# A change to a kernel

A Trainium2 kernel in raw Bass. Each change is traced through the code before it is run; then its result is given, and at the end why.

## The inputs

The reference program's inputs, by name, type and shape:

~~~text
dense_ctx: float32 [2048, 16]
ids: int32 [2048, 16]
tbl_0: float32 [1000, 256]
tbl_1: float32 [1000, 256]
tbl_2: float32 [1250, 256]
tbl_3: float32 [12500, 256]
tbl_4: float32 [1000, 256]
tbl_5: float32 [1250, 256]
tbl_6: float32 [1250, 256]
tbl_7: float32 [1000, 256]
tbl_8: float32 [1000, 256]
tbl_9: float32 [12500, 256]
tbl_10: float32 [1000, 256]
tbl_11: float32 [1000, 256]
tbl_12: float32 [12500, 256]
tbl_13: float32 [12500, 256]
tbl_14: float32 [12500, 256]
tbl_15: float32 [1000, 256]
W_top1: float32 [64, 512]
b_top1: float32 [512]
W_top2: float32 [512, 256]
b_top2: float32 [256]
W_top3: float32 [256, 1]
L0_rec_Ws: float32 [3, 16, 256]
L0_rec_bs: float32 [3, 16]
~~~

## The kernel

This version passes the check below. Lines that stand in the diff are not repeated here, as marked.

~~~python
# ... lines 1 to 7 stand in the diff
NB = B // P
NC = E // P
FB = 4
NK = F // FB
COLS = F * P
BANK = FB * P
PIECE = FB * BANK
# ... lines 15 to 33 stand in the diff
def turn(t, k, c):
    return NK * NC * t + NC * block_order(t).index(k) + c + 1
def pair(t, f, g, c):
    return NP * t + PAIRS.index((f, g, c)) + 1
# ... lines 38 to 61 stand in the diff
    ctx = ExitStack()
    with ctx:
        def sb(name, shape, dt=f32):
            return ctx.enter_context(nc.sbuf_tensor(name, shape, dt))
        def sem(name):
            return ctx.enter_context(nc.semaphore(name))
        gathered = sb("gathered", [P, 2, F, E])
        xt = sb("xt", [P, 2, NC, COLS])
        squares = sb("squares", [P, NC, COLS])
# ... lines 71 to 91 stand in the diff
        bt2 = sb("bt2", [P, 2])
        h1 = sb("h1", [P, 4, WIDE])
# ... lines 94 to 107 stand in the diff
        pair_done = sem("pair_done")
        first_inner_ready = sem("first_inner_ready")
        inner_ready = sem("inner_ready")
        inner_done = sem("inner_done")
        squares_ready = sem("squares_ready")
# ... lines 113 to 139 stand in the diff
            return ap.rearrange("p (f b) -> p f b", f=FB).unsqueeze(2).to_broadcast([P, FB, FB, P])
        def over_f(ap):
            return ap.rearrange("p (g b) -> p g b", g=FB).unsqueeze(1).to_broadcast([P, FB, FB, P])
        def piece(ap):
            return ap.rearrange("p (f g b) -> p f g b", f=FB, g=FB)
        def inner_product(engine, t, d, k0):
            x = xt[:, t % 2, :, :].rearrange("p c (k n) -> p c k n", k=NK)[:, :, k0:, :]
            n = P * (FB - d)
            into = inner[:, :, k0:, min(d, 2) - 1, :]
            into = into[:, :, :, 2 * P:3 * P] if d == 3 else into[:, :, :, 0:n]
            return engine.tensor_tensor(into, x[:, :, :, 0:n], x[:, :, :, P * d:P * d + n], ALU.mult)
        @block.gpsimd
        def _(pool):
            pool.wait_ge(idx_loaded, 16)
            def gather(t):
                for k in block_order(t):
                    if t >= 2:
                        pool.wait_ge(block_done, turn(t - 2, k, NC - 1))
                    for f in range(FB * k, FB * (k + 1)):
                        pool.indirect_dma_start(
                            out=gathered[:, t % 2, f, :], out_offset=None, in_=tables[f],
                            in_offset=bass.IndirectOffsetOnAxis(ap=idx[:, F * t + f:F * t + f + 1].bitcast(u32),
                                                                axis=0),
                        ).then_inc(rows_loaded[t % 2][k], 16)
            def inner_products(t):
                pool.wait_ge(xt_ready, NK * NC * (t + 1))
                pool.wait_ge(inner_done, t)
                for d in range(1, FB):
                    inner_product(nc.gpsimd, t, d, 0).then_inc(inner_ready, 1)
            for t in range(3):
                gather(t)
            for t in range(1, NB):
                inner_products(t)
                if t + 2 < NB:
                    gather(t + 2)
        @block.sync
        def _(sp):
# ... lines 177 to 210 stand in the diff
                f, g, c = PAIRS[n]
                dve.wait_ge(xt_ready, max(turn(t, f, c), turn(t, g, c)))
                if NP * t + n >= RING:
                    dve.wait_ge(pair_done, NP * t + n - RING + 1)
                nc.vector.tensor_tensor(piece(prods[:, (NP * t + n) % RING, :]), over_f(x_bank(g, c)[:, :]),
# ... lines 216 to 242 stand in the diff
            def evacuate(t, k, c):
                act.wait_ge(block_done, turn(t, k, c))
                if t >= 2 and k == 0 and c == 0:
                    act.wait_ge(pair_ready, NP * (t - 1))
                    act.wait_ge(inner_ready, (FB - 1) * (t - 2))
                if t >= 1 and k == 0 and c == 0:
                    act.wait_ge(u_done, t)
                nc.scalar.activation(columns(t, k, c), x_bank(k, c)[:, :], ACT.Copy).then_inc(xt_ready, 1)
            def square(t):
                if t:
                    act.wait_ge(squares_done, t)
                for c in range(NC):
                    nc.scalar.activation(squares[:, c, :], xt[:, t % 2, c, :], ACT.Square).then_inc(squares_ready, 1)
            def clip(t, group):
                n = clipped(t, group) - 1
                if group == "squares":
                    act.wait_ge(squares_done, t + 1)
                elif group == "inner":
                    act.wait_ge(inner_done, t + 1)
                else:
                    act.wait_ge(pair_done, NP * t + 4 * ("ABC".index(group) + 1))
                if n >= RELUS:
                    act.wait_ge(added, n - RELUS + 1)
                width = {"squares": 2 * P, "inner": 3 * P}.get(group, BANK)
                bank = ps_misc if group in ("squares", "inner") else ps_pairs
                once = group == "squares"
# ... lines 269 to 300 stand in the diff
                    done = nc.scalar.activation(y[0:1, 0:width], bank[0:1, 0:width], ACT.Copy)
                done.then_inc(top_ready, 1)
# ... lines 303 to 359 stand in the diff
        def _(pe):
            pe.wait_ge(ident_loaded, 16)
            def transposes(t, k, c):
                r = t % 2
                pe.wait_ge(rows_loaded[r][k], 16 * FB * (t // 2 + 1))
                if k == 2:
                    pe.wait_ge(xt_ready, turn(t, 0, c))
                elif k == 3:
                    pe.wait_ge(pair_ready, pair(t, 0, 1, c))
                elif t:
                    pe.wait_ge(pair_ready, pair(t - 1, k + 1, k + 2, c))
                for i in range(FB):
                    last = nc.tensor.transpose(x_bank(k, c)[:, P * i:P * (i + 1)],
                                               gathered[:, r, FB * k + i, P * c:P * (c + 1)], ident[:])
                last.then_inc(block_done, 1)
            def misc_free(t, what):
                if what == "u":
                    if t:
                        pe.wait_ge(clip_ready, clipped(t - 1, "inner"))
                elif what == "squares":
                    pe.wait_ge(u_ready, t + 1)
                else:
                    pe.wait_ge(clip_ready, clipped(t, "squares"))
            def contract(t, n):
                part, group = n // 2 % 2, n // 4
                c = n % NC
                pe.wait_ge(pair_ready, NP * t + n + 1)
                if n % 4 == 0 and (t or group):
                    pe.wait_ge(clip_ready, clipped(t, "ABC"[group - 1]) if group else clipped(t - 1, "C"))
                for q in range(FB):
                    last = nc.tensor.matmul(ps_pairs[ROWS * q:ROWS * (q + 1), :], w0_sb[:, part, c, :],
                                            prods[:, (NP * t + n) % RING, BANK * q:BANK * (q + 1)],
                                            start=(part == c == 0), stop=(part == 1 and c == NC - 1))
                last.then_inc(pair_done, 1)
            def contract_squares(t):
                misc_free(t, "squares")
                for c in range(NC):
                    pe.wait_ge(squares_ready, NC * t + c + 1)
                    for part in range(2):
                        for q in range(FB):
                            f = FB * q + 2 * part
                            last = nc.tensor.matmul(ps_misc[ROWS * q:ROWS * (q + 1), 0:2 * P], w0_sb[:, part, c, :],
                                                    squares[:, c, P * f:P * (f + 2)],
                                                    start=(part == c == 0), stop=(part == 1 and c == NC - 1))
                last.then_inc(squares_done, 1)
# ... lines 405 to 411 stand in the diff
                else:
                    pe.wait_ge(first_inner_ready, FB - 1)
                for part in range(2):
                    for c in range(NC):
                        for q in range(FB):
                            last = nc.tensor.matmul(ps_misc[ROWS * q:ROWS * (q + 1), 0:3 * P], w0_sb[:, part, c, :],
                                                    inner[:, c, q, part, :],
                                                    start=(part == c == 0), stop=(part == 1 and c == NC - 1))
                last.then_inc(inner_done, 1)
# ... lines 421 to 589 stand in the diff
    import numpy as np
    import concourse.bacc as bacc
    from concourse import mybir as mb
    from concourse.bass_utils import run_bass_kernel_spmd
    f4 = np.float32
    get = lambda n: np.asarray(inputs[n])
    Ws, bs = get("L0_rec_Ws"), get("L0_rec_bs")
    wt = Ws.reshape(L, O, NC, P).transpose(3, 2, 0, 1)
# ... lines 598 to 634 stand in the diff
        "b_top2": np.ascontiguousarray(get("b_top2").reshape(2, P).T),
    }
    nc = bacc.Bacc("TRN2", target_bir_lowering=False, num_devices=1)
    aps = [nc.dram_tensor(f"in_{n}", a.shape, mb.dt.from_np(a.dtype), kind="ExternalInput").ap()
           for n, a in arrays.items()]
    out = nc.dram_tensor("out_y", (NB, P), mb.dt.float32, kind="ExternalOutput").ap()
    tower(nc, aps[:F], *aps[F:], out)
    r = run_bass_kernel_spmd(nc, [{f"in_{n}": a for n, a in arrays.items()}], core_ids=[0])
    return np.asarray(r.results[0]["out_y"]).reshape(B, 1)
~~~

## The check

Each version is built for the chip and then run in the instruction-level simulator with its race detector on. The run must end, and the outputs must be finite and agree with the reference within bounds. A version can fail by a data race, a semaphore race, a deadlock, NaN or inf, wrong values, a read of memory that it has not written, or a refusal by the build. The simulator fills memory that was never written with NaN and refuses most reads of bytes that still belong to an earlier tile.

## Change 1, to the kernel above

~~~diff
--- before.py
+++ after.py
@@ -1,7 +1,6 @@
 import concourse.bass as bass
 from concourse import mybir
 from contextlib import ExitStack
-from itertools import chain
 B, F, E, L, O = 2048, 16, 256, 3, 16
 DENSE, H1, H2 = 16, 512, 256
 P = 128
@@ -15,19 +14,20 @@
 ROWS = 2 * O
 FF = F * F
 LAST = NB - 1
-STEPS = NB + 1
 PAIRS = [(f, g, c) for f, g in ((0, 1), (0, 2), (1, 2), (0, 3), (1, 3), (2, 3)) for c in range(NC)]
 NP = len(PAIRS)
-RING = 4
-ZRING = 2
-NZ = NK
+RING = 5
+ZRING = 3
+HALF = O // 2
+NZ = 4
+LAYER_AFTER = (2, 3, 8, 10)
+NIN = L * O + DENSE
 GROUPS = ["A", "squares", "B", "inner", "C"]
 NG = len(GROUPS)
 RELUS = 2
-CHUNKS = [(0, 4), (4, 4), (8, 4), (12, 2), (14, 1), (15, 1)]
+CHUNKS = [(0, 4), (4, 4), (8, 4), (12, 2), (14, 2)]
 NCHUNK = len(CHUNKS)
-NJOBS = 7
-SHARE = 3
+NJOBS = 8
 WIDE = 4 * P
 def block_order(t):
     return (0, 1, 2, 3) if t == 0 else (0, 2, 1, 3)
@@ -38,24 +38,13 @@
 def clipped(t, group):
     return NG * t + GROUPS.index(group) + 1
 def top_jobs(t):
-    size = [1] * 4 + [4] * 2 + [2]
     jobs = []
-    for n, (first, tiles) in enumerate(CHUNKS):
-        start = first + tiles + 2
-        if tiles == 4:
-            jobs += [(n, j, size[j]) for j in range(NJOBS) if t == min(NB, start + max(0, j - 3))]
-        elif t == start and t < STEPS + 1:
-            jobs += [(n, j, size[j]) for j in range(NJOBS)]
+    for n, (first, tiles) in enumerate(CHUNKS[:-1]):
+        start = first + tiles + 1 if n < NCHUNK - 2 else NB
+        jobs += [(n, j) for j in range(NJOBS) if t == min(NB, start + max(0, j - 4))]
     return jobs
-def moves(s):
-    z0 = [(0, O, s)] if s < NB else []
-    z1 = [(ROWS * q + O, O, s - 1) for q in range(1, FB)] if 1 <= s <= NB else []
-    z2 = [(ROWS * q, O, s - 2) for q in range(1, FB)] if 2 <= s <= NB else []
-    return z0 + z1 + z2
-def moved(s):
-    return 16 * sum(len(moves(i)) for i in range(s + 1))
-def tower(nc, tables, ids, dense, w0, wu, bias0, bias12, identity, pick0, pick12, select, w_top1, w_top2, w_top3,
-          b_top1, b_top2, out):
+def tower(nc, tables, ids, dense, w0, wu, bias0, bias12, identity, pick0, w_top1, w_top2, w_top3, b_top1, b_top2,
+          out):
     f32, i32, u32 = mybir.dt.float32, mybir.dt.int32, mybir.dt.uint32
     ALU = mybir.AluOpType
     ACT = mybir.ActivationFunctionType
@@ -71,21 +60,19 @@
         prods = sb("prods", [P, RING, PIECE])
         inner = sb("inner", [P, NC, NK, 2, 3 * P])
         relus = sb("relus", [P, RELUS, BANK])
-        u_sb = sb("u_sb", [P, 2, BANK])
+        u_sb = sb("u_sb", [P, 2, L - 1, O, F])
         zprods = sb("zprods", [P, ZRING, PIECE])
-        zs = sb("zs", [P, 2, P])
-        ztop = sb("ztop", [P, NB, P])
+        zt = sb("zt", [P, NB, NIN])
+        ztop = sb("ztop", [NIN, WIDE])
         idx = sb("idx", [P, NB * F], i32)
         w0_sb = sb("w0_sb", [P, 2, NC, ROWS])
-        wu_sb = sb("wu_sb", [P, 2, NC, ROWS])
+        wu_sb = sb("wu_sb", [P, NC, ROWS])
         bias0_sb = sb("bias0_sb", [P, 1])
         bias0x2 = sb("bias0x2", [P, 1])
-        bias12_sb = sb("bias12_sb", [P, 1])
+        bias12_sb = sb("bias12_sb", [P, 2 * O])
         ident = sb("ident", [P, P])
-        pick0_sb = sb("pick0_sb", [P, ROWS])
-        pick12_sb = sb("pick12_sb", [P, ROWS])
-        select_sb = sb("select_sb", [P, F, P])
-        wt1 = sb("wt1", [P, 2, H1])
+        pick0_sb = sb("pick0_sb", [P, O])
+        wt1 = sb("wt1", [NIN, H1])
         wt2 = sb("wt2", [P, 4, H2])
         wt3 = sb("wt3", [P, 2, ROWS])
         bt1 = sb("bt1", [P, 4])
@@ -94,14 +81,13 @@
         h2 = sb("h2", [P, 2, WIDE])
         y = sb("y", [1, WIDE])
         ps = [ctx.enter_context(nc.psum_tensor(f"ps{i}", [P, BANK], f32)) for i in range(8)]
-        ps_x, ps_pairs, ps_misc, ps_z, ps_sum = ps[0:4], ps[4], ps[5], ps[6], ps[7]
+        ps_x, ps_pairs, ps_misc, ps_z = ps[0:4], ps[4], ps[5], ps[6:8]
         idx_loaded = sem("idx_loaded")
         ident_loaded = sem("ident_loaded")
         consts_loaded = sem("consts_loaded")
         top_loaded = sem("top_loaded")
         rows_loaded = [[sem(f"rows_loaded{r}{k}") for k in range(NK)] for r in range(2)]
         bias_ready = sem("bias_ready")
-        sum_cleared = sem("sum_cleared")
         block_done = sem("block_done")
         xt_ready = sem("xt_ready")
         pair_ready = sem("pair_ready")
@@ -113,27 +99,21 @@
         squares_done = sem("squares_done")
         clip_ready = sem("clip_ready")
         added = sem("added")
-        zs_ready = sem("zs_ready")
         u_done = sem("u_done")
         u_ready = sem("u_ready")
-        cleared = sem("cleared")
         dense_loaded = sem("dense_loaded")
-        z_moved = sem("z_moved")
-        z_done = sem("z_done")
         zprods_ready = sem("zprods_ready")
-        zclip_ready = sem("zclip_ready")
-        zadded = sem("zadded")
+        zsummed = sem("zsummed")
+        z1_ready = sem("z1_ready")
         top_done = sem("top_done")
         top_ready = sem("top_ready")
         stored = sem("stored")
         block = ctx.enter_context(nc.Block())
-        NCONST, NTOP = 7, 5
+        NCONST, NTOP = 5, 5
         def x_bank(k, c):
             return ps_x[c if k % 2 == 0 else NC + c]
-        def z_bank(s, i):
-            return ps_z if i == 0 or s < NB - 1 else ps_x[i - 1]
         def top_bank(n, j):
-            return (ps_misc, ps_pairs, *ps_x, ps_z)[j] if n == NCHUNK - 1 else ps_misc
+            return (ps_misc, *ps_x, ps_misc, ps_pairs, ps_misc)[j] if n >= NCHUNK - 2 else ps_misc
         def columns(t, k, c):
             return xt[:, t % 2, c, BANK * k:BANK * (k + 1)]
         def over_g(ap):
@@ -177,34 +157,22 @@
             sp.dma_start(idx[:], ids).then_inc(idx_loaded, 16)
             sp.dma_start(ident[:], identity).then_inc(ident_loaded, 16)
             for dst, src in ((w0_sb[:], w0), (wu_sb[:], wu), (bias0_sb[:], bias0), (bias12_sb[:], bias12),
-                             (pick0_sb[:], pick0), (pick12_sb[:], pick12), (select_sb[:], select)):
+                             (pick0_sb[:], pick0)):
                 sp.dma_start(dst, src).then_inc(consts_loaded, 16)
-            sp.wait_ge(cleared, 1)
-            sp.dma_start(ztop[O:ROWS, :, :], dense).then_inc(dense_loaded, 16)
+            sp.dma_start(zt[:, :, L * O:NIN], dense).then_inc(dense_loaded, 16)
             for dst, src in ((wt1[:], w_top1), (wt2[:], w_top2), (wt3[:], w_top3), (bt1[:], b_top1),
                              (bt2[:], b_top2)):
                 sp.dma_start(dst, src).then_inc(top_loaded, 16)
-            def move_z(s):
-                sp.wait_ge(zs_ready, s + 1)
-                for row, rows, t in moves(s):
-                    sp.dma_start(ztop[row:row + rows, t, :], zs[row:row + rows, s % 2, :]).then_inc(z_moved, 16)
             def store(n):
                 first, tiles = CHUNKS[n]
                 sp.wait_ge(top_ready, NJOBS * (n + 1))
                 sp.dma_start(out[first:first + tiles, :].rearrange("a p -> (a p)").unsqueeze(0),
                              y[:, 0:P * tiles]).then_inc(stored, 16)
-            for t in range(NB + 2):
-                if t:
-                    move_z(t - 1)
-                for n, j, _ in top_jobs(t):
-                    if j == NJOBS - 1:
-                        store(n)
-            store(NCHUNK - 1)
+            for n in range(NCHUNK):
+                store(n)
             sp.wait_ge(stored, 16 * NCHUNK)
         @block.vector
         def _(dve):
-            nc.vector.memset(ps_sum[:, 0:P], 0.0).then_inc(sum_cleared, 1)
-            nc.vector.memset(ztop[:, LAST, :], 0.0).then_inc(cleared, 1)
             dve.wait_ge(consts_loaded, 16 * NCONST)
             nc.vector.tensor_tensor(bias0x2[:], bias0_sb[:], bias0_sb[:], ALU.add).then_inc(bias_ready, 1)
             def product(t, n):
@@ -216,27 +184,31 @@
                                         over_g(columns(t, f, c)), ALU.mult).then_inc(pair_ready, 1)
             def layer_product(s, i):
                 n = NZ * s + i
-                dve.wait_ge(u_ready, s + 1)
-                dve.wait_ge(z_done, n + 1)
+                layer, half = i // 2, i % 2
+                if layer == 0:
+                    dve.wait_ge(u_ready, s + 1)
+                    dve.wait_ge(added, NG * (s + 1))
+                else:
+                    dve.wait_ge(z1_ready, s + 1)
                 if n >= ZRING:
-                    dve.wait_ge(zadded, n - ZRING + 1)
-                nc.vector.tensor_tensor(piece(zprods[:, n % ZRING, :]), over_f(z_bank(s, i)[:, :]),
-                                        over_g(u_sb[:, s % 2, :]), ALU.mult).then_inc(zprods_ready, 1)
+                    dve.wait_ge(zsummed, n - ZRING + 1)
+                z = ps_z[s % 2][:, O * layer:O * (layer + 1)]
+                u = u_sb[:, s % 2, layer, HALF * half:HALF * (half + 1), :]
+                into = zprods[:, n % ZRING, :].rearrange("p (o g f) -> p o g f", o=HALF, g=F)
+                nc.vector.tensor_tensor(into, z.unsqueeze(1).unsqueeze(3).to_broadcast([P, HALF, F, F]),
+                                        u.unsqueeze(2).to_broadcast([P, HALF, F, F]),
+                                        ALU.mult).then_inc(zprods_ready, 1)
             for t in range(NB):
-                for i in range(NZ):
-                    product(t, 2 * i)
-                    product(t, 2 * i + 1)
-                    if t:
-                        layer_product(t - 1, i)
-                if t == 0:
-                    dve.wait_ge(xt_ready, NK * NC)
-                    for d in range(1, FB):
-                        inner_product(nc.vector, 0, d, 0).then_inc(first_inner_ready, 1)
-                for n in range(2 * NZ, NP):
+                for n in range(NP):
+                    if t == 0 and n == 2 * NZ:
+                        dve.wait_ge(xt_ready, NK * NC)
+                        for d in range(1, FB):
+                            inner_product(nc.vector, 0, d, 0).then_inc(first_inner_ready, 1)
                     product(t, n)
-            for s in (NB - 1, NB):
-                for i in range(NZ):
-                    layer_product(s, i)
+                    if t and n in LAYER_AFTER:
+                        layer_product(t - 1, LAYER_AFTER.index(n))
+            for i in range(NZ):
+                layer_product(LAST, i)
         @block.scalar
         def _(act):
             act.wait_ge(bias_ready, 1)
@@ -269,32 +241,37 @@
                 nc.scalar.activation(relus[:, n % RELUS, 0:width], bank[:, 0:width], ACT.Relu,
                                      bias=(bias0_sb if once else bias0x2)[:, 0:1],
                                      scale=1.0 if once else 2.0).then_inc(clip_ready, 1)
-            def keep_sums(s):
-                act.wait_ge(sum_cleared, 1)
-                act.wait_ge(added, NG * min(s + 1, NB))
-                if s:
-                    act.wait_ge(zadded, NZ * s)
-                if s >= 2:
-                    act.wait_ge(z_moved, moved(s - 1))
-                nc.scalar.activation(zs[:, s % 2, :], ps_sum[:, 0:P], ACT.Copy).then_inc(zs_ready, 1)
             def keep_u(s):
                 act.wait_ge(u_done, s + 1)
                 if s >= 2:
                     act.wait_ge(zprods_ready, NZ * (s - 1))
-                nc.scalar.activation(u_sb[:, s % 2, :], ps_misc[:, :], ACT.Copy).then_inc(u_ready, 1)
-            def layer_clip(s, i):
+                nc.scalar.activation(u_sb[:, s % 2, :, :, :], ps_misc[:, :].rearrange("p (f l o) -> p l o f", f=F, l=2),
+                                     ACT.Copy).then_inc(u_ready, 1)
+            def layer_sum(s, i):
                 n = NZ * s + i
+                layer, half = i // 2, i % 2
                 act.wait_ge(zprods_ready, n + 1)
-                z = zprods[:, n % ZRING, :]
-                nc.scalar.activation(z, z, ACT.Relu, bias=bias12_sb[:, 0:1]).then_inc(zclip_ready, 1)
+                for m in range(HALF):
+                    o = O * layer + HALF * half + m
+                    z = zprods[:, n % ZRING, FF * m:FF * (m + 1)]
+                    last = nc.scalar.activation(z, z, ACT.Relu, bias=bias12_sb[:, o:o + 1],
+                                                accum_out=zt[:, s, O + o:O + o + 1])
+                last.then_inc(zsummed, 1)
+            def keep_z(s):
+                act.wait_ge(zsummed, NZ * s + 2)
+                nc.scalar.activation(ps_z[s % 2][:, O:2 * O], zt[:, s, O:2 * O], ACT.Copy)
+                nc.scalar.activation(zt[:, s, 0:O], ps_z[s % 2][:, 0:O], ACT.Copy).then_inc(z1_ready, 1)
             def top(n, j):
                 act.wait_ge(top_done, NJOBS * n + j + 1)
                 bank, width = top_bank(n, j), P * CHUNKS[n][1]
-                if j < 4:
-                    done = nc.scalar.activation(h1[:, j, 0:width], bank[:, 0:width], ACT.Relu, bias=bt1[:, j:j + 1])
-                elif j < 6:
-                    done = nc.scalar.activation(h2[:, j - 4, 0:width], bank[:, 0:width], ACT.Relu,
-                                                bias=bt2[:, j - 4:j - 3])
+                if j == 0:
+                    done = nc.scalar.activation(ztop[:, 0:width], bank[0:NIN, 0:width], ACT.Copy)
+                elif j < 5:
+                    done = nc.scalar.activation(h1[:, j - 1, 0:width], bank[:, 0:width], ACT.Relu,
+                                                bias=bt1[:, j - 1:j])
+                elif j < 7:
+                    done = nc.scalar.activation(h2[:, j - 5, 0:width], bank[:, 0:width], ACT.Relu,
+                                                bias=bt2[:, j - 5:j - 4])
                 else:
                     if n:
                         act.wait_ge(stored, 16 * n)
@@ -303,57 +280,50 @@
             for k in range(3):
                 for c in range(NC):
                     evacuate(0, k, c)
-            for t in range(NB + 2):
-                steady, steps = t < NB, t >= 1
-                if 1 <= t <= NB:
+            for t in range(NB):
+                steps, more, jobs = t >= 1, t + 1 < NB, top_jobs(t)
+                if steps:
+                    evacuate(t, 1, 1)
                     clip(t - 1, "C")
-                if 1 <= t < NB:
-                    evacuate(t, 1, 1)
-                if steps:
-                    keep_sums(t - 1)
-                if t == NB:
-                    keep_u(t)
-                if t >= NB:
-                    for i in range(NZ):
-                        layer_clip(t - 1, i)
-                        for n, j, _ in top_jobs(t)[SHARE * i:SHARE * (i + 1)]:
-                            top(n, j)
-                    continue
                 evacuate(t, 3, 0)
                 evacuate(t, 3, 1)
-                if steps:
-                    layer_clip(t - 1, 0)
+                if t >= 2:
+                    layer_sum(t - 2, 3)
                 keep_u(t)
                 square(t)
+                if steps:
+                    layer_sum(t - 1, 0)
                 clip(t, "A")
                 if steps:
-                    layer_clip(t - 1, 1)
+                    layer_sum(t - 1, 1)
+                    keep_z(t - 1)
                 clip(t, "squares")
-                jobs = top_jobs(t)
-                first_layer = len(jobs) == 4
                 if jobs:
                     act.wait_ge(top_loaded, 16 * NTOP)
-                if first_layer:
-                    top(*jobs[0][:2])
-                    top(*jobs[1][:2])
-                if t + 1 < NB:
+                early = 3 if len(jobs) > 1 else 0
+                for n, j in jobs[:early]:
+                    top(n, j)
+                if more:
                     for k in (0, 2):
                         for c in range(NC):
                             evacuate(t + 1, k, c)
-                if steps:
-                    layer_clip(t - 1, 2)
-                if first_layer:
-                    top(*jobs[2][:2])
-                    top(*jobs[3][:2])
-                elif jobs:
-                    top(*jobs[0][:2])
+                for n, j in jobs[early:]:
+                    top(n, j)
                 clip(t, "B")
                 if steps:
-                    layer_clip(t - 1, 3)
+                    layer_sum(t - 1, 2)
                 clip(t, "inner")
-                if t + 1 < NB:
+                if more:
                     evacuate(t + 1, 1, 0)
-            keep_sums(NB + 1)
+            clip(LAST, "C")
+            layer_sum(LAST - 1, 3)
+            for n, j in top_jobs(NB):
+                top(n, j)
+            layer_sum(LAST, 0)
+            layer_sum(LAST, 1)
+            keep_z(LAST)
+            layer_sum(LAST, 2)
+            layer_sum(LAST, 3)
             for j in range(NJOBS):
                 top(NCHUNK - 1, j)
         @block.tensor
@@ -405,7 +375,7 @@
             def contract_inner(t):
                 misc_free(t, "inner")
                 if top_jobs(t):
-                    n, j, _ = top_jobs(t)[-1]
+                    n, j = top_jobs(t)[-1]
                     pe.wait_ge(top_ready, NJOBS * n + j + 1)
                 if t:
                     pe.wait_ge(inner_ready, (FB - 1) * t)
@@ -421,169 +391,105 @@
             def add_sums(t, group):
                 n = clipped(t, group) - 1
                 pe.wait_ge(clip_ready, n + 1)
-                if group == "A" and t:
-                    pe.wait_ge(zs_ready, t)
+                if group == "A" and t >= 2:
+                    pe.wait_ge(zprods_ready, NZ * (t - 1))
                 count = {"squares": 2, "inner": 3}.get(group, FB)
                 for i in range(count):
-                    last = nc.tensor.matmul(ps_sum[0:ROWS, 0:P], pick0_sb[:], relus[:, n % RELUS, P * i:P * (i + 1)],
+                    last = nc.tensor.matmul(ps_z[t % 2][:, 0:O], relus[:, n % RELUS, P * i:P * (i + 1)], pick0_sb[:],
                                             start=(group == "A" and i == 0), stop=(group == "C" and i == count - 1))
-                    if i == count - 1:
-                        last.then_inc(added, 1)
-                    yield
-            def repeat_z(s, i):
-                if i == 0:
-                    pe.wait_ge(zs_ready, s + 1)
-                if NZ * s + i:
-                    pe.wait_ge(zprods_ready, NZ * s + (i if s < NB - 1 else 0))
-                if s == NB - 1 and i:
-                    pe.wait_ge(pair_ready, NP * NB)
-                for g in range(FB):
-                    last = nc.tensor.matmul(z_bank(s, i)[:, P * g:P * (g + 1)], select_sb[:, FB * i + g, :],
-                                            zs[:, s % 2, :], start=(g == 0), stop=(g == FB - 1),
-                                            skip_group_check=True)
-                last.then_inc(z_done, 1)
-            def add_layer(s, i, *sums):
-                n = NZ * s + i
-                pe.wait_ge(zclip_ready, n + 1)
-                beside = chain(*sums)
-                for m in range(F):
-                    x = F * i + m
-                    q = 1 + x % 3
-                    last = nc.tensor.matmul(ps_sum[ROWS * q:ROWS * (q + 1), 0:P], pick12_sb[:],
-                                            zprods[:, n % ZRING, P * m:P * (m + 1)],
-                                            start=(x < 3), stop=(x >= FB * F - 3))
-                    if q == 3:
-                        next(beside, None)
-                last.then_inc(zadded, 1)
-                for _ in beside:
-                    pass
+                last.then_inc(added, 1)
             def make_u(s):
                 misc_free(s, "u")
-                if s < NB:
-                    pe.wait_ge(xt_ready, NK * NC * (s + 1))
-                halves = [h for h in range(2) if 0 <= s - h < NB]
-                for h in halves:
+                pe.wait_ge(xt_ready, NK * NC * (s + 1))
+                for f in range(F):
                     for c in range(NC):
-                        for j in range(NK):
-                            last = nc.tensor.matmul(ps_misc[ROWS * j:ROWS * (j + 1), :], wu_sb[:, h, c, :],
-                                                    columns(s - h, j, c), start=(h == halves[0] and c == 0),
-                                                    stop=(h == halves[-1] and c == NC - 1))
+                        last = nc.tensor.matmul(ps_misc[:, ROWS * f:ROWS * (f + 1)],
+                                                xt[:, s % 2, c, P * f:P * (f + 1)], wu_sb[:, c, :],
+                                                start=(c == 0), stop=(c == NC - 1))
                 last.then_inc(u_done, 1)
-            def top(n, j, part=None):
+            def top(n, j, parts=None):
                 first, tiles = CHUNKS[n]
                 bank, width = top_bank(n, j), P * tiles
-                last_chunk = n == NCHUNK - 1
-                if part in (None, 0) and not last_chunk:
-                    if NJOBS * n + j:
+                if parts is None or 0 in parts:
+                    if n < NCHUNK - 2:
+                        if NJOBS * n + j:
+                            pe.wait_ge(top_ready, NJOBS * n + j)
+                        t = first + tiles + 1 + max(0, j - 4)
+                        pe.wait_ge(clip_ready, clipped(t, "squares") if t < NB else clipped(LAST, "inner"))
+                    elif j < 2:
                         pe.wait_ge(top_ready, NJOBS * n + j)
-                    if j == 0:
-                        pe.wait_ge(top_loaded, 16 * NTOP)
-                        pe.wait_ge(dense_loaded, 16)
-                        pe.wait_ge(z_moved, moved(first + tiles + 1))
-                    t = first + tiles + 2 + (max(0, j - 3) if tiles == 4 else 0)
-                    if t < NB:
-                        pe.wait_ge(clip_ready, clipped(t, "squares"))
-                if j < 4:
-                    rows = slice(P * j, P * (j + 1))
-                    done = nc.tensor.matmul(bank[:, 0:width], wt1[:, 0, rows],
-                                            ztop[:, first:first + tiles, :].rearrange("p a b -> p (a b)"),
-                                            start=True, stop=not last_chunk)
-                    if last_chunk:
-                        done = nc.tensor.matmul(bank[:, 0:width], wt1[:, 1, rows], zs[:, (NB + 1) % 2, :],
-                                                start=False, stop=True)
+                        pe.wait_ge(clip_ready, clipped(LAST, "inner"))
+                if j == 0:
+                    pe.wait_ge(zsummed, NZ * (first + tiles))
+                    pe.wait_ge(dense_loaded, 16)
+                    for t in range(tiles):
+                        done = nc.tensor.transpose(bank[0:NIN, P * t:P * (t + 1)], zt[:, first + t, :], ident[:])
                     done.then_inc(top_done, 1)
                     return
-                weights, h, count = (wt2, h1, 4) if j < 6 else (wt3, h2, 2)
-                into = bank[:, 0:width] if j < 6 else bank[0:ROWS, 0:width]
-                for c in range(count) if part is None else [part]:
-                    pe.wait_ge(top_ready, NJOBS * n + (c + 1 if j < 6 else 5 + c))
-                    m = weights[:, c, P * (j - 4):P * (j - 3)] if j < 6 else weights[:, c, :]
+                if j < 5:
+                    pe.wait_ge(top_loaded, 16 * NTOP)
+                    nc.tensor.matmul(bank[:, 0:width], wt1[:, P * (j - 1):P * j], ztop[:, 0:width],
+                                     start=True, stop=True).then_inc(top_done, 1)
+                    return
+                weights, h, count = (wt2, h1, 4) if j < 7 else (wt3, h2, 2)
+                into = bank[:, 0:width] if j < 7 else bank[0:ROWS, 0:width]
+                for c in range(count) if parts is None else parts:
+                    pe.wait_ge(top_ready, NJOBS * n + (c + 2 if j < 7 else 6 + c))
+                    m = weights[:, c, P * (j - 5):P * (j - 4)] if j < 7 else weights[:, c, :]
                     done = nc.tensor.matmul(into, m, h[:, c, 0:width], start=(c == 0), stop=(c == count - 1))
                     if c == count - 1:
                         done.then_inc(top_done, 1)
             def top_slot(t, slot):
                 jobs = top_jobs(t)
-                if len(jobs) == 4:
-                    top(*jobs[slot][:2])
-                elif jobs:
-                    n, j, count = jobs[0]
-                    if slot < count:
-                        top(n, j, slot)
+                if len(jobs) == 5:
+                    for n, j in (jobs[:2], jobs[2:3], jobs[3:4], jobs[4:])[slot]:
+                        top(n, j)
+                elif jobs and slot < (4 if jobs[0][1] < 7 else 2):
+                    top(*jobs[0], parts=[slot])
             for k in range(3):
                 for c in range(NC):
                     transposes(0, k, c)
             pe.wait_ge(consts_loaded, 16 * NCONST)
-            pe.wait_ge(sum_cleared, 1)
-            for t in range(NB + 2):
-                steps = t >= 1
-                if 1 <= t <= NB:
+            for t in range(NB):
+                steps, more = t >= 1, t + 1 < NB
+                if steps:
+                    transposes(t, 1, 1)
                     contract(t - 1, NP - 1)
-                if 1 <= t < NB:
-                    transposes(t, 1, 1)
-                if 1 <= t <= NB:
-                    for _ in add_sums(t - 1, "C"):
-                        pass
-                if steps:
-                    repeat_z(t - 1, 0)
-                if t == NB:
-                    make_u(t)
-                if t >= NB:
-                    for i in range(1, NZ):
-                        repeat_z(t - 1, i)
-                    for i in range(NZ):
-                        add_layer(t - 1, i)
-                        for n, j, _ in top_jobs(t)[SHARE * i:SHARE * (i + 1)]:
-                            top(n, j)
-                    continue
+                    add_sums(t - 1, "C")
                 for c in range(NC):
+                    contract(t, c)
                     transposes(t, 3, c)
-                    contract(t, c)
                 make_u(t)
-                if steps:
-                    repeat_z(t - 1, 1)
-                    add_layer(t - 1, 0)
                 contract(t, 2)
                 contract(t, 3)
                 contract_squares(t)
-                if steps:
-                    add_layer(t - 1, 1, add_sums(t, "A"))
-                    repeat_z(t - 1, 2)
-                else:
-                    for _ in add_sums(t, "A"):
-                        pass
+                add_sums(t, "A")
                 top_slot(t, 0)
                 contract(t, 4)
                 top_slot(t, 1)
-                if t + 1 < NB:
+                if more:
                     transposes(t + 1, 0, 0)
                 contract(t, 5)
-                if t + 1 < NB:
+                if more:
                     for k, c in ((0, 1), (2, 0), (2, 1)):
                         transposes(t + 1, k, c)
                 top_slot(t, 2)
-                if steps:
-                    add_layer(t - 1, 2, add_sums(t, "squares"))
-                    repeat_z(t - 1, 3)
-                else:
-                    for _ in add_sums(t, "squares"):
-                        pass
+                add_sums(t, "squares")
                 top_slot(t, 3)
                 contract(t, 6)
                 contract(t, 7)
                 contract_inner(t)
-                if steps:
-                    add_layer(t - 1, 3, add_sums(t, "B"))
-                else:
-                    for _ in add_sums(t, "B"):
-                        pass
+                add_sums(t, "B")
                 contract(t, 8)
-                for _ in add_sums(t, "inner"):
-                    pass
+                add_sums(t, "inner")
                 contract(t, 9)
                 contract(t, 10)
-                if t + 1 < NB:
+                if more:
                     transposes(t + 1, 1, 0)
-            pe.wait_ge(zs_ready, STEPS + 1)
+            contract(LAST, NP - 1)
+            add_sums(LAST, "C")
+            for n, j in top_jobs(NB):
+                top(n, j)
             for j in range(NJOBS):
                 top(NCHUNK - 1, j)
 def kernel(**inputs):
@@ -598,37 +504,20 @@
     o = np.arange(O)
     w0 = np.zeros((P, 2, NC, ROWS), f4)
     w0[:, 0, :, :O] = w0[:, 1, :, O:] = wt[:, :, 0]
-    wu = np.zeros((P, 2, NC, ROWS), f4)
-    wu[:, 0, :, :O] = wt[:, :, 1]
-    wu[:, 1, :, O:] = wt[:, :, 2]
-    pick0 = np.zeros((FB, 2, O, ROWS), f4)
-    pick0[:, :, o, o] = 1
-    pick12 = np.zeros((FB, 2, O, ROWS), f4)
-    pick12[:, 0, o, O + o] = 1
-    pick12[:, 1, o, o] = 1
-    select = np.zeros((FB, 2, O, F, FB, 2, O), f4)
-    for g in range(F):
-        select[0, 0, g, g, :, 0, :] = 1
-        select[1:, 1, g, g, :, 1, :] = 1
-    w1 = get("W_top1")
-    w_top1 = np.zeros((FB, 2, O, 2, H1), f4)
-    w_top1[0, 0, :, 0], w_top1[0, 1, :, 0] = w1[:O], w1[L * O:]
-    w_top1[1:, 1, :, 0] = w1[O:2 * O]
-    w_top1[1:, 0, :, 0] = w_top1[1:, 0, :, 1] = w1[2 * O:3 * O]
+    wu = np.ascontiguousarray(wt[:, :, 1:]).reshape(P, NC, ROWS)
+    pick0 = np.ascontiguousarray(np.broadcast_to(np.eye(O, dtype=f4), (P // O, O, O))).reshape(P, O)
     w_top3 = np.zeros((P, 2, ROWS), f4)
     w_top3[:, :, 0] = get("W_top3").reshape(2, P).T
     arrays = {f"tbl_{f}": get(f"tbl_{f}") for f in range(F)} | {
         "ids": np.ascontiguousarray(get("ids").reshape(NB, P, F).transpose(1, 0, 2)).reshape(P, NB * F),
-        "dense": np.ascontiguousarray(get("dense_ctx").T).reshape(DENSE, NB, P),
+        "dense": np.ascontiguousarray(get("dense_ctx").reshape(NB, P, DENSE).transpose(1, 0, 2)),
         "w0": w0,
         "wu": wu,
         "bias0": np.ascontiguousarray(np.broadcast_to(bs[0], (P // O, O))).reshape(P, 1),
-        "bias12": np.ascontiguousarray(np.broadcast_to(bs[1:].reshape(1, 2 * O), (FB, 2 * O))).reshape(P, 1),
+        "bias12": np.ascontiguousarray(np.broadcast_to(bs[1:].reshape(1, 2 * O), (P, 2 * O))),
         "identity": np.eye(P, dtype=f4),
-        "pick0": pick0.reshape(P, ROWS),
-        "pick12": pick12.reshape(P, ROWS),
-        "select": select.reshape(P, F, P),
-        "w_top1": w_top1.reshape(P, 2, H1),
+        "pick0": pick0,
+        "w_top1": get("W_top1"),
         "w_top2": np.ascontiguousarray(get("W_top2").reshape(4, P, H2).transpose(1, 0, 2)),
         "w_top3": w_top3,
         "b_top1": np.ascontiguousarray(get("b_top1").reshape(4, P).T),
~~~

### Trace

1. The diff, in order.
 - Constants: `RING` 4→5, `ZRING` 2→3, `NZ=4`, `LAYER_AFTER`, five `CHUNKS`, `NJOBS=8`, a new `top_jobs`; `moves` goes.
 - Buffers: `u_sb [P,2,2,16,16]`, `zt [P,16,64]`, `ztop [64,512]`; `select`, `zs`, `pick12` go. `ps_z` becomes banks 6 and 7.
 - Semaphores: `zsummed` and `z1_ready` are new; `zs_ready`, `z_moved`, `z_done`, `zadded`, `zclip_ready`, `cleared` and `sum_cleared` go. `NCONST` is 5.
 - Sync: dense goes to `zt[:, :, 48:64]`; stores run in order.
 - Vector: `layer_product` broadcasts z from PSUM.
 - Scalar: `layer_sum` with `accum_out`, `keep_z`, a new `top`, a new order.
 - Tensor: `add_sums`, `make_u`, `top`, `top_slot` and the order.
 - Host: new layouts.

2. Space per partition, in bytes: gathered 32768, xt 32768, squares 16384, prods 5·8192=40960, inner 24576, relus 4096, u_sb 4096, zprods 3·8192=24576, zt 4096, ztop 2048, idx 1024, w0 512, wu 256, bias0 pair 8, bias12 128, ident 512, pick0 64, wt1 2048, wt2 4096, wt3 256, bt1 and bt2 24, h1 8192, h2 4096, y 2048. The sum is 209632. The Trainium skill's SBUF page gives about 208 KiB usable, so about 3,200 bytes remain; padding a few small tensors stays below that. PSUM is still eight banks.

3. Names and arguments. Constant DMAs are w0, wu, bias0, bias12, pick0: five, as `NCONST`. The dict order ids, dense, w0, wu, bias0, bias12, identity, pick0, w_top1... matches `tower`. `chain` has no remaining user in the printed lines. Closed.

4. Is the arithmetic the same? `add_sums` multiplies relus (rows 32q+16part+o, 128 columns) by `pick0` (eight stacked 16×16 identities), giving [batch,16]. `make_u` gives column 32f+16l+o, and `keep_u` permutes it to (l,o,f). `into` has 8·16·16=2048 elements, a full PIECE; z broadcasts over o and f, u over g, so every z[g]·u[o,f] appears. `o = O*layer + HALF*half + m` covers 0..31 and matches `bs[1:]` flattened. Sums land at `zt` 16..47, z0 at 0..15, dense at 48..63: the order of W_top1's 64 rows. Values agree, taking `accum_out` as the sum of its one instruction.

5. Does `make_u`'s repeated `start` spoil sums in `ps_misc`? Each f slice runs c=0 with start, then c=1 immediately. The next start clears bits, not data, as the Trainium skill's PSUM page says, and the earlier slice is finished. For `ps_z[t%2]`, one group runs from A to C and nothing else starts in that bank.

6. Who touches `ps_z[s%2]`? Layer 0 products wait `added` NG·(s+1). `keep_z(s)` waits `zsummed` 4s+2, hence both layer 0 products are finished and PE's group is closed; it writes columns 16..31 and then copies 0..15. Layer 1 products wait `z1_ready` s+1. PE's A for t waits `zprods_ready` 4(t-1), all reads of t-2. For s=0 the bank is 6 while t=1 writes bank 7; for t=15 the wait is 56. No two engines meet in a bank.

7. Does `z1_ready`, on the second copy only, cover the first PSUM write? Both are ScalarE engine instructions, and the skill's PSUM page calls that queue strict FIFO. The increment is on an engine instruction, not a nop. The same holds for `zsummed` on the eighth activation. FIFO is stated more plainly for issue than completion, so some residue stays. The reads of `zt` 16..31 in `keep_z` have a real wait on `zsummed`.

8. Rings. Layer product n waits `zsummed` n-2 for three slots: n=3 waits 1, correct. Product n waits `pair_done` n-4 for five slots, correct. `keep_u(s)` waits `zprods_ready` 4(s-1), all readers of its half.

9. Can the new order deadlock? Middle trip t=6. ScalarE: evacuate(6,1,1) needs PE's transposes(6,1,1), needing `pair_ready` 72, product (5,11); DVE needs `pair_done` 67 and earlier layer work. clip(5,C) needs contract(5,11), next on PE. PE contract(6,0) needs `clip_ready` 30, given. transposes(6,3,c) need product (6,c), available. Then `layer_sum(4,3)` needs product 20, issued after product (5,10). `keep_u(6)` needs make_u, whose `xt_ready` 56 is met. DVE `layer_product(5,0)`, after product (6,2), needs added 30, u_ready 6, zsummed 18: all past. `(5,1)` needs 19, given by `layer_sum(4,2)` in trip 5. `(5,2)`, after product 8, needs `z1_ready` 6 and zsummed 20, both before clip squares. `(5,3)` needs 21, past. No cycle.

10. First trip: PE runs contract(0,0) before transposes(0,3,0); product (0,0) needs only blocks 0 and 1, already evacuated. The first inner products wait `xt_ready` 8 and precede contract_inner(0).

11. Transposition order: blocks 0,2,1 then 3, with (1,0) at the end of a trip and (1,1) at the next start. That matches `turn` for both `block_done` and `xt_ready`.

12. Top jobs. Chunk 0: j 0..4 at t=5, then 5,6,7 at t=6,7,8. PE slots at t=5: (0,1),(2),(3),(4); ScalarE takes three before evacuating trip 6. PE's slot 1 needs contract(5,4), which needs clip A, already done. Slot 2 follows the transposes, which ScalarE evacuates next; slot 3 follows the squares sum. Every order agrees. `contract_inner` waits for the trip's last job before reusing `ps_misc`.

13. End. `top_jobs(16)` is (2,7) and all of chunk 3. PE (3,0) waits `zsummed` 56, reached when `layer_sum(13,3)` ran at t=15. `ps_x` banks are free since contract(15,11) waited `pair_ready` 192. Jobs 2..4 omit a `top_ready` wait, but job 1 waited 25, so `ztop` is written. Job 5's `ps_misc` was drained by job 0; job 7 waits `top_ready` 8n+6, draining job 5. Chunk 4 waits `top_ready` 32 and `zsummed` 64; ScalarE issues `layer_sum(15,3)` first. The `y` reuse waits `stored` 16n, and sync stores in chunk order.

14. New operands: transposes read [128,64] and write [64,128] in a bank; `ztop` and `wt1` both have K=64; DVE has one PSUM input; ScalarE writes fp32 to PSUM. All are legal. `zt` bytes 0..47 are written by ScalarE and 48..63 by the dense DMA, both waited for before the transpose.

15. Weighing: no fault was followed to a failure. The riskiest new access is DVE's read of `ps_z[:, 16:32]`, closed by `act.wait_ge(zsummed, NZ * s + 2)` before the write and `dve.wait_ge(z1_ready, s + 1)` after it. The remaining doubts are the residue of step 7, the `accum_out` meaning and the 3 KiB margin. The forecast is a pass.

Verdict before the run: it passes the check (chance of passing: 84 in 100).

### Result

The version passed the check. It also gave the right result on a Trainium2 chip.

## Why change 1 passed

A near version deadlocked:

~~~text
DeadlockException: Deadlock detected!
simulate(): machine quiescent with 15 timeline(s) still parked — deadlock:
  Core 0: ACT waits for PE, PE waits for ACT.
  Core 0: ACT is stuck at I-2271 (Activation, kernel.py:273): top_done (Sem130) is 5 and must be >= 6. PE I-4555 (Matmult, kernel.py:438) would add 1, but comes 12 instructions after I-4539, where PE is stuck; 34 more instructions would add to it.
  Core 0: PE is stuck at I-4539 (Matmult, kernel.py:341): xt_ready (Sem114) is 56 and must be >= 57. ACT I-2276 (Activation, kernel.py:222) would add 1, but comes 3 instructions after I-2271, where ACT is stuck; 71 more instructions would add to it.
[cut]
~~~

From that version to this one:

~~~diff
--- before.py
+++ after.py
@@ -301,5 +301,6 @@
                 if jobs:
                     act.wait_ge(top_loaded, 16 * NTOP)
-                for n, j in jobs[:3]:
+                early = 3 if len(jobs) > 1 else 0
+                for n, j in jobs[:early]:
                     top(n, j)
                 if more:
@@ -307,5 +308,5 @@
                         for c in range(NC):
                             evacuate(t + 1, k, c)
-                for n, j in jobs[3:]:
+                for n, j in jobs[early:]:
                     top(n, j)
                 clip(t, "B")
~~~

The easiest place to break is ScalarE's order around a trip with one top job. At t=6, `top_jobs` gives only (0,5). PE spreads it with `top(*jobs[0], parts=[slot])` over four slots, and only the part `c == count - 1`, in slot 3, adds to `top_done`. Slots 2 and 3 come after the next trip's transposes of blocks 0 and 2, and `transposes(7, 2, 0)` waits for `xt_ready` at `turn(7, 0, 0)` = 57, which ScalarE's `evacuate(7, 0, 0)` supplies.

`early = 3 if len(jobs) > 1 else 0` puts a lone job after those evacuations. With five jobs, the first three finish in PE slots 0 and 1, before any wait on a k=0 evacuation, so three early ones are safe.

The near version ran `jobs[:3]`, which includes the lone job. Its message fits: ACT waits for `top_done` 6 (8·0+5+1) from I-4555, PE is stuck at I-4539 on `xt_ready` 57, and I-2276, which would supply it, comes 3 instructions after I-2271. The rule comes from the code and the message: each engine takes its own stream in order, so a wait must not precede the instruction that the other engine needs in order to satisfy it.

The trace in hindsight. The forecast was right, but the decisive order was only half tested. Step 12 traced the five-job trip t=5 correctly, then wrote "Every order agrees" without walking t=6, where one job is split over four slots. Step 9 did walk t=6 and left its top job out. The conclusion is true, but the line with `early` was never quoted. Recounted and correct: the 209632 bytes, the waits 72, 67, 18 to 21 and 56, and the end values 25, 32 and 64. One slip is in step 14: `zt` 0..47 and 48..63 are float32 columns of a tile's row, not bytes; the legality conclusion does not change. The result settles the step 2 margin of about 3,200 bytes and the `accum_out` meaning assumed in step 4. For step 7, the simulator and the chip run both gave right results.

To carry over. When one engine's work item is split over slots around another item, compare the place where its last part signals with the place where the consumer waits for it. Do this for every shape of the job list, the single-job trip as well as the full one.
